# Ordering of the shift-row copies on the Pool engine against its other work in the attention phase

A Trainium2 kernel in raw Bass, reviewed for correctness before it was run.

## The reference

~~~python
import numpy as np
import jax
import jax.numpy as jnp
def _softmax(x, axis=-1):
    return jax.nn.softmax(x, axis=axis)
def _gelu(x):
    return jax.nn.gelu(x, approximate=True)
def _silu(x):
    return jax.nn.silu(x)
def _sigmoid(x):
    return jax.nn.sigmoid(x)
def _layernorm(x, axis=-1, eps=1e-05):
    m = jnp.mean(x, axis=axis, keepdims=True)
    v = jnp.var(x, axis=axis, keepdims=True)
    return (x - m) / jnp.sqrt(v + eps)
def _scatter_add(tgt, idx, src, axis=0):
    return tgt.at[idx].add(src)
def _segment_sum(src, seg, n):
    return jax.ops.segment_sum(src, seg, n)
kernel_name = 'mk_recurrent_d1_jaxref_r4_b70172'
def setup_inputs(seed: int=0):
    np.random.seed(seed)
    _w = jnp.asarray
    def _L0_attn_setup():
        import jax, jax.numpy as jnp
        import numpy as np
        NUM_HEADS = 16
        key = jax.random.key(seed)
        ks = jax.random.split(key, 11)
        B, S, D = (4, 256, 256)
        M = 128
        hd = D // NUM_HEADS
        s = 0.02
        return {'x': jax.random.normal(ks[0], (B, S, D), jnp.float32), 'Wq': jax.random.normal(ks[1], (D, D), jnp.float32) * s, 'bq': jax.random.normal(ks[2], (D,), jnp.float32) * s, 'Wk': jax.random.normal(ks[3], (D, D), jnp.float32) * s, 'bk': jax.random.normal(ks[4], (D,), jnp.float32) * s, 'Wv': jax.random.normal(ks[5], (D, D), jnp.float32) * s, 'bv': jax.random.normal(ks[6], (D,), jnp.float32) * s, 'Wo': jax.random.normal(ks[7], (D, D), jnp.float32) * s, 'bo': jax.random.normal(ks[8], (D,), jnp.float32) * s, 'rel_k': jax.random.normal(ks[9], (2 * M + 1, hd), jnp.float32), 'rel_v': jax.random.normal(ks[10], (2 * M + 1, hd), jnp.float32)}
    _L0_attn_in = _L0_attn_setup()
    def _L0_ffn_setup():
        import jax, jax.numpy as jnp
        import numpy as np
        D = 256
        H = 1024
        E = 8
        B, N = (2, 512)
        key = jax.random.key(seed)
        ks = jax.random.split(key, 5)
        x = jax.random.normal(ks[0], (B, N, D), dtype=jnp.float32)
        W1 = jax.random.normal(ks[1], (E, D, H), dtype=jnp.float32) / np.sqrt(D)
        W2 = jax.random.normal(ks[2], (E, H, D), dtype=jnp.float32) / np.sqrt(H)
        Wg = jax.random.normal(ks[3], (D, E), dtype=jnp.float32) / np.sqrt(D)
        bg = jax.random.normal(ks[4], (E,), dtype=jnp.float32) * 0.01
        return {'x': x, 'W1': W1, 'W2': W2, 'Wg': Wg, 'bg': bg}
    _L0_ffn_in = _L0_ffn_setup()
    _d = {'L0_attn_x': _L0_attn_in['x'], 'L0_attn_Wq': _L0_attn_in['Wq'], 'L0_attn_bq': _L0_attn_in['bq'], 'L0_attn_Wk': _L0_attn_in['Wk'], 'L0_attn_bk': _L0_attn_in['bk'], 'L0_attn_Wv': _L0_attn_in['Wv'], 'L0_attn_bv': _L0_attn_in['bv'], 'L0_attn_Wo': _L0_attn_in['Wo'], 'L0_attn_bo': _L0_attn_in['bo'], 'L0_attn_rel_k': _L0_attn_in['rel_k'], 'L0_attn_rel_v': _L0_attn_in['rel_v'], 'L0_ffn_W1': _L0_ffn_in['W1'], 'L0_ffn_W2': _L0_ffn_in['W2'], 'L0_ffn_Wg': _L0_ffn_in['Wg'], 'L0_ffn_bg': _L0_ffn_in['bg']}
    _x0 = _d['L0_attn_x']
    _d['L0_attn_x'] = jax.random.normal(jax.random.fold_in(jax.random.key(seed), 1), (2, 2048, 256), dtype=_x0.dtype)
    del _x0
    return _d
def reference(L0_attn_x, L0_attn_Wq, L0_attn_bq, L0_attn_Wk, L0_attn_bk, L0_attn_Wv, L0_attn_bv, L0_attn_Wo, L0_attn_bo, L0_attn_rel_k, L0_attn_rel_v, L0_ffn_W1, L0_ffn_W2, L0_ffn_Wg, L0_ffn_bg):
    def _L0_attn_ref(x, Wq, bq, Wk, bk, Wv, bv, Wo, bo, rel_k, rel_v):
        import jax, jax.numpy as jnp
        import numpy as np
        NUM_HEADS = 16
        B, S, D = x.shape
        H = NUM_HEADS
        hd = D // H
        M = (rel_k.shape[0] - 1) // 2
        def proj(W, b):
            return (x @ W.T + b).reshape(B, S, H, hd).transpose(0, 2, 1, 3)
        q = proj(Wq, bq)
        k = proj(Wk, bk)
        v = proj(Wv, bv)
        r = jnp.arange(S)
        idx = jnp.clip(r[None, :] - r[:, None], -M, M) + M
        rpk = rel_k[idx]
        rpv = rel_v[idx]
        content = jnp.einsum('bhqd,bhkd->bhqk', q, k)
        relative = jnp.einsum('bhqd,qkd->bhqk', q, rpk)
        scores = (content + relative) / jnp.sqrt(jnp.float32(hd))
        w = jax.nn.softmax(scores, axis=-1)
        out = jnp.einsum('bhqk,bhkd->bhqd', w, v) + jnp.einsum('bhqk,qkd->bhqd', w, rpv)
        out = out.transpose(0, 2, 1, 3).reshape(B, S, D)
        return out @ Wo.T + bo
    def _L0_ffn_ref(x, W1, W2, Wg, bg):
        import jax, jax.numpy as jnp
        import numpy as np
        D = 256
        H = 1024
        E = 8
        B, N = (2, 512)
        b, n, d = x.shape
        e = Wg.shape[1]
        xf = x.reshape(b * n, d)
        logits = xf @ Wg + bg
        one_hot = jax.nn.one_hot(jnp.argmax(logits, axis=-1), e, dtype=x.dtype)
        h = jax.nn.gelu(jnp.einsum('td,edh->eth', xf, W1), approximate=True)
        y = jnp.einsum('eth,ehd->etd', h, W2)
        out = jnp.einsum('etd,te->td', y, one_hot)
        return out.reshape(b, n, d)
    x = L0_attn_x
    xn = _layernorm(x, axis=-1)
    s = _L0_attn_ref(xn, L0_attn_Wq, L0_attn_bq, L0_attn_Wk, L0_attn_bk, L0_attn_Wv, L0_attn_bv, L0_attn_Wo, L0_attn_bo, L0_attn_rel_k, L0_attn_rel_v)
    g = _silu(_L0_ffn_ref(xn, L0_ffn_W1, L0_ffn_W2, L0_ffn_Wg, L0_ffn_bg))
    x = x + s * g
    return x
_drawn_inputs = setup_inputs
def setup_inputs(seed=0):
    import zlib
    import numpy as np
    out = dict(_drawn_inputs(seed))
    spreads = {}
    factors = {'L0_attn_Wq': 4.998,
     'L0_attn_bq': 8.0,
     'L0_attn_Wk': 8.0,
     'L0_attn_bk': 64.0,
     'L0_attn_Wv': 8.0,
     'L0_attn_bv': 25.07,
     'L0_attn_bo': 7.984,
     'L0_attn_rel_k': 4.4,
     'L0_ffn_bg': 7.518}
    for name, (base, spread) in spreads.items():
        noise = np.random.default_rng([zlib.crc32(name.encode()), seed]).standard_normal(out[name].shape)
        drawn = base * np.exp(spread * noise) if base else spread * noise
        out[name] = jnp.asarray(drawn.astype(out[name].dtype))
    for name, factor in factors.items():
        out[name] = (out[name] * factor).astype(out[name].dtype)
    return out
~~~

## The kernel before

This version failed with a data race:

~~~text
RaceCondition: Serialization hazard (Pool instruction with Q7 core 6 writing SBUF partitions 96-111 then Pool instruction with Q7 core 0 writing SBUF partitions 96-111): the earlier instruction is Pool instruction #112 and engine Pool is only synchronized with Pool instructions through #109 when the current instruction issues; two Q7 cores both reading, or both writing, the same 16 SBUF partitions at the same time can corrupt data and hang the Pool engine (seen on trn2 hardware). Make the Pool engine wait for the earlier instruction's completion before it issues the current one.
Earlier instruction:
I-4752 :  PL TensorTensor out=[dt.float32@rel0_set+1:[[2048, 128], [512, 4], [384, 2], [1, 127]]] in=[dt.float32@rel0_set+128:[[2048, 128], [256, 8], [0, 127]], dt.float32@zero_set:[[8, 128], [1, 8], [0, 127]]] op=AluOpType.add  update:S[sides_done]++1
Current instruction:
I-4754 :  PL TensorCopy wait:S[rows_tp]>=1 out=[dt.bfloat16@q_back0_set+196608:[[2048, 6], [128, 4], [1, 32]]] in=[dt.bfloat16@shT_set:[[128, 6], [1, 128]]] 
~~~

Parts that the change does not touch are left out, as marked.

~~~python
from contextlib import ExitStack
import concourse.bass as bass
from concourse import mybir
F32 = mybir.dt.float32
BF16 = mybir.dt.bfloat16
I32 = mybir.dt.int32
ALU = mybir.AluOpType
ACT = mybir.ActivationFunctionType
AX_X = mybir.AxisListType.X
P = 128
B, S, D = 2, 2048, 256
HEADS, HD = 16, 16
NBH = HEADS * B
NB = S // P
TILES = B * S // P
DC = D // P
M = 128
NE, FF = 8, 1024
FC = FF // P
XT = TILES + NE - 1
RING = 3
OUT_ROWS = (TILES + RING) * P
EPS = 1e-5
SCALE = HD ** -0.5
LOWEST = -3.0e38
TERMS = 3
KTERM = (2, 1, 0, 1, 0, 0)
RUNS = (3, 2, 1)
ROWS = sum(RUNS) * HD
SHIFTS = 6
ALLROWS = ROWS + SHIFTS
BAND = 3 * P
RELS = 2 * M + 1
WIN = 4 * P
NEARW = 2 * M
CH = 4
CW = S // CH
LAG_R = 14
LAG_T = 18
LAG_O = LAG_T + 5
def band_blocks(i):
    return [j for j in (i - 1, i, i + 1) if 0 <= j < NB]
def runs(blocks):
    out = []
    for b in blocks:
        if out and out[-1][0] + out[-1][1] == b:
            out[-1][1] += 1
        else:
            out.append([b, 1])
    return out
# ... lines 51 to 53 left out
def chain(eng, sem):
    count = [0]
    def link(ins):
        count[0] += 1
        ins.then_inc(sem, 1)
        eng.wait_ge(sem, count[0])
    return link
def project(nc, io, dram, con, lg_all, pos_i, expert_i):
    CT = 4
    CHUNKS = TILES // CT
    QT = 2 * CT
    PAIRS = CHUNKS // 2
    CTOK = CT * P
    HALF = HEADS // DC
    FIRST, REST = slice(0, QT), slice(QT, TILES)
    STACK_COUNT = 16 * 2 * TERMS
    with ExitStack() as ctx:
        def sb(name, shape, dt):
            return ctx.enter_context(nc.sbuf_tensor(name, shape, dt))
        def sem(name):
            return ctx.enter_context(nc.semaphore(name))
# ... lines 75 to 93 left out
        tp = [ctx.enter_context(nc.psum_tensor(f"tp{i}", [P, 512], F32)) for i in range(2)]
        pq = [ctx.enter_context(nc.psum_tensor(f"pq{i}", [P, 512], F32)) for i in range(2)]
        pv = [ctx.enter_context(nc.psum_tensor(f"pv{i}", [P, 512], F32)) for i in range(2)]
# ... lines 97 to 116 left out
        pr = ctx.enter_context(nc.psum_tensor("pr", [P, 2, TILES * NE], F32))
# ... lines 118 to 157 left out
        with nc.Block() as block:
# ... lines 159 to 217 left out
            def _(dve):
# ... lines 219 to 300 left out
                TE = [P, TILES, NE]
# ... lines 302 to 319 left out
                ET = [P, NE, TILES]
# ... lines 321 to 336 left out
                XE = [P, XT, NE]
# ... lines 338 to 384 left out
            def _(pe):
# ... lines 386 to 392 left out
                def queries_keys(c, half):
                    pe.wait_ge(xT_evac, c * CT + CT)
                    for u in range(4):
                        w = wq if u < 2 else wk
                        wait(pe, qk_evac, c * 4 + u - 1)
                        for d in range(DC):
# ... lines 399 to 417 left out
                    turn(c0, 0)
                    values(c0 - 1, 1)
                    queries_keys(c0, 0)
                    turn(c0 + 1, 1)
                    values(c0, 0)
                queries_keys(CHUNKS - 1, 1)
                values(CHUNKS - 1, 1)
                pe.wait_ge(tri_set, 3)
                pe.wait_ge(oh_ready, 1)
                ohv = oh[:, :, :].rearrange("p t e -> p (t e)")
                nc.tensor.matmul(pr[:, 0, :], before[:, :], ohv, start=True, stop=True)
                nc.tensor.matmul(pr[:, 1, :], ones[:, :], ohv, start=True, stop=True).then_inc(counts_mm, 1)
def attend(nc, io, dram, con, pos_i, slots, attn):
    with ExitStack() as ctx:
        def sb(name, shape, dt):
            return ctx.enter_context(nc.sbuf_tensor(name, shape, dt))
        def sem(name):
            return ctx.enter_context(nc.semaphore(name))
        def two(name, shape, dt):
            return [sb(f"{name}{i}", shape, dt) for i in range(2)]
        q_front = two("q_front", [ROWS, S], BF16)
        k_front = two("k_front", [ROWS, S], BF16)
        q_back = two("q_back", [ALLROWS, S], BF16)
        k_left = two("k_left", [ALLROWS, S], BF16)
        k_right = two("k_right", [ALLROWS, S], BF16)
        rel = two("rel", [P, CH, WIN], F32)
        band = two("band", [P, NB, BAND], F32)
        pwin = two("pwin", [P, CH, NEARW], F32)
        pwin_T = sb("pwin_T", [P, 2, S], F32)
        left_T = sb("left_T", [P, NB, P], F32)
        left_mask = sb("left_mask", [P, P], BF16)
        probs_T = two("probs_T", [P, S], F32)
        v_far = [two(f"v_far{k}", [P, NB, 32], F32) for k in range(2)]
        rv_ends = sb("rv_ends", [P, 2, HD], F32)
        rv_win = sb("rv_win", [P, 2, 32], F32)
        rv_left = sb("rv_left", [P, 32], F32)
        part = sb("part", [P, NB, 3, CH], F32)
        lm = sb("lm", [P, CH, 3], F32)
        rmax = two("rmax", [P, NB], F32)
        negm = two("negm", [P, NB], F32)
        neg_scale = sb("neg_scale", [P, 1], F32)
        rel_ends = two("rel_ends", [P, NB, 3], F32)
        sh = sb("sh", [P, CH, 2], F32)
        shb = two("shb", [P, CH, 32], BF16)
        shT = sb("shT", [P, CH, 32], BF16)
        rden = sb("rden", [P, NB], F32)
        zero = sb("zero", [P, CH, 2], F32)
        empty = sb("empty", [P, XT, 2], I32)
        tok_i = sb("tok_i", [P, TILES, 2], I32)
        outT = pwin_T[:, 0, S - CW:S]
        v_raw = pwin_T[:, 1, S - CW:S - CW + NB * HD].rearrange("p (i d) -> p i d", d=HD)
        ps1 = [ctx.enter_context(nc.psum_tensor(f"ps1_{i}", [P, 512], F32)) for i in range(2)]
        pst = [ctx.enter_context(nc.psum_tensor(f"pst{i}", [P, 512], F32)) for i in range(2)]
        pout = ctx.enter_context(nc.psum_tensor("pout", [P, 512], F32))
        prel = ctx.enter_context(nc.psum_tensor("prel", [P, 512], F32))
        pband = ctx.enter_context(nc.psum_tensor("pband", [P, 512], F32))
        psmall = ctx.enter_context(nc.psum_tensor("psmall", [P, 512], F32))
        pnear = psmall[:, 0:NEARW]
        const_in = sem("const_in")
        const_set = sem("const_set")
        shift_set = sem("shift_set")
        qf_in = [sem(f"qf_in{i}") for i in range(2)]
        kf_in = [sem(f"kf_in{i}") for i in range(2)]
        back_in = [sem(f"back_in{i}") for i in range(2)]
        v_in = sem("v_in")
        v_built = sem("v_built")
        s1_mm = sem("s1_mm")
        s1_used = sem("s1_used")
        r_mm = sem("r_mm")
        r_evac = sem("r_evac")
        ends_done = sem("ends_done")
        sides_done = sem("sides_done")
        rel_out = [sem(f"rel_out{r}") for r in range(4)]
        rel_in = [[sem(f"rel_in{p}{r}") for r in range(4)] for p in range(2)]
        max_link = sem("max_link")
        rmax_ready = sem("rmax_ready")
        negm_ready = sem("negm_ready")
        shift_link = sem("shift_link")
        shift_ready = sem("shift_ready")
        rows_tp = sem("rows_tp")
        rows_copied = sem("rows_copied")
        band_ready = sem("band_ready")
        prob_out = [sem(f"prob_out{r}") for r in range(4)]
        win_in = [sem(f"win_in{i}") for i in range(2)]
        st_mm = sem("st_mm")
        exp_done = sem("exp_done")
        pv_done = sem("pv_done")
        bandT_mm = sem("bandT_mm")
        bandT_evac = sem("bandT_evac")
        winT_mm = sem("winT_mm")
        winT_evac = sem("winT_evac")
        left_ready = sem("left_ready")
        near_pv = sem("near_pv")
        all_pv = sem("all_pv")
        out_evac = sem("out_evac")
        back_mm = sem("back_mm")
        den_ready = sem("den_ready")
        norm_done = sem("norm_done")
        tok_set = sem("tok_set")
        slots_set = sem("slots_set")
        slots_filled = sem("slots_filled")
        x_copied = sem("x_copied")
        slots_in = sem("slots_in")
        class Step:
            def __init__(self, hb, off):
                self.dn, self.s = divmod(off, NB)
                self.hb = hb
                self.par = self.dn % 2
                self.head = hb + self.dn // 2
                self.n = hb * 2 + self.dn
                self.r, self.g = divmod(self.s, CH)
                self.valid = not isinstance(hb, int) or 0 <= self.n < NBH
            def count(self, per, more):
                return self.sum(2 * per, self.dn * per + more)
            def count2(self, per, more):
                return self.sum(per, self.dn // 2 * per + more)
            def sum(self, per, more):
                return self.hb * per + more if more else (self.hb - 1) * per + per
        def at_start(hb):
            return isinstance(hb, int) and hb == 0
        def at_end(hb):
            return isinstance(hb, int) and hb == HEADS - 1
        def loop(step):
            for hb in range(HEADS):
                for off in range(-NB if at_start(hb) else 0, 2 * NB + (LAG_O if at_end(hb) else 0)):
                    step(hb, off)
        def pieces(j, g, gap_right, gap_left):
            blocks = range(CH * g, CH * g + CH)
            sel = dict(right=[i for i in blocks if i <= j - gap_right], left=[i for i in blocks if i >= j + gap_left])
            return [(kind, (at[0] - CH * g) * P, (at[-1] + 1 - CH * g) * P) for kind, at in sel.items() if at]
        def far_pieces(j, g):
            return pieces(j, g, 2, 2)
        def all_pieces(j, g):
            return pieces(j, g, 0, 1)
        def near_columns(j):
            bl = band_blocks(j)
            return bl[0] * P, (bl[-1] + 1) * P
        CONSTS = 20
        with nc.Block() as block:
            @block.sync
            def _(sp):
                def step(hb, off):
                    if at_start(hb) and off == 1 - NB:
                        sp.dma_start(rv_ends[:, 0, :], io["rel_v"][0, :].partition_broadcast(P)).then_inc(const_in, 16)
                        sp.dma_start(rv_ends[:, 1, :], io["rel_v"][2 * M, :].partition_broadcast(P)).then_inc(const_in, 16)
                        sp.wait_ge(const_set, 1)
                        sp.dma_start(rv_win[:, 0, 0:HD], io["rel_v"][0:M, :]).then_inc(const_in, 16)
                        sp.dma_start(rv_win[:, 1, 0:HD], io["rel_v"][M:2 * M, :]).then_inc(const_in, 16)
                        sp.wait_ge(const_set, CONSTS + 3)
                    if off % NB == 0:
                        x = Step(hb, off + NB)
                        if x.valid:
                            wait(sp, s1_mm, x.count(64, -64))
                            load_stack(q_front[x.par], q_tab, 0, x, qf_in[x.par])
                            load_stack(k_front[x.par], k_tab, 1, x, kf_in[x.par])
                    if off % NB == 2:
                        x = Step(hb, off)
                        if x.valid:
                            wait(sp, st_mm, x.count(64, -64))
                            load_stack(q_back[x.par], q_tab, 0, x, back_in[x.par])
                            load_stack(k_left[x.par], k_tab, 1, x, back_in[x.par])
                            load_stack(k_right[x.par], k_tab, 1, x, back_in[x.par])
                    if off % NB == 4:
                        x = Step(hb, off)
                        if x.valid:
                            wait(sp, near_pv, x.count(2, -2))
                            wait(sp, v_built, x.count(1, 0))
                            sp.dma_start(v_raw, v_tab[x.n]).then_inc(v_in, 16)
                    if hb == 1 and off < TILES:
# ... lines 587 to 589 left out
                        sp.dma_start(slots[:, :, :], dram["slots"].rearrange("(t p) k -> p t k", p=P)).then_inc(slots_in, 16)
                    if off % CH != 1:
                        return
                    y = Step(hb, off - 9)
                    if y.valid:
                        sp.wait_ge(band_ready, y.count(16, 4 * y.r + 4))
                        wait(sp, win_in[y.r % 2], y.count(32, 16 * (y.r // 2 + 1) - 32))
                        sp.dma_start(dram["band_p"][y.par, 4 * y.r:4 * y.r + 4].rearrange("s p w -> p s w"),
                                     band[y.par][:, 4 * y.r:4 * y.r + 4, :]).then_inc(prob_out[y.r], 16)
                    x = Step(hb, off + LAG_R - 7)
                    r = x.r
                    if x.valid:
                        sp.wait_ge(rel_out[r], x.count(16, 16))
                        wait(sp, bandT_mm, x.count(16, min(4 * r + 5, NB) - 32))
                        wait(sp, prob_out[r], x.count(16, -16))
                        s0, s1 = 4 * r + (r == 0), 4 * r + 4 - (r == 3)
                        sp.dma_start(band[x.par][:, s0:s1, :], sheared(dram["rel"], x.par, s0, s1 - s0, WIN, WIN - 1, P, BAND)).then_inc(rel_in[x.par][r], 16)
                        if r == 0:
                            sp.dma_start(band[x.par][:, 0, P:BAND], sheared(dram["rel"], x.par, 0, 1, WIN, WIN - 1, 2 * P, BAND - P)[:, 0, :]).then_inc(rel_in[x.par][r], 16)
                        if r == 3:
                            sp.dma_start(band[x.par][:, NB - 1, 0:BAND - P], sheared(dram["rel"], x.par, NB - 1, 1, WIN, WIN - 1, P, BAND - P)[:, 0, :]).then_inc(rel_in[x.par][r], 16)
                    z = Step(hb, off - 13)
                    if z.valid:
                        sp.wait_ge(prob_out[z.r], z.count(16, 16))
                        wait(sp, winT_mm, z.count(16, 4 * z.r + 4 - 8))
                        sp.dma_start(pwin[z.r % 2][:, :, :], sheared(dram["band_p"], z.par, 4 * z.r, 4, BAND, BAND + 1, 0, NEARW)).then_inc(win_in[z.r % 2], 16)
                    x = Step(hb, off + LAG_R - 3)
                    r = x.r
                    if x.valid:
                        sp.wait_ge(sides_done, x.count(4, r + 1))
                        wait(sp, rel_in[x.par][r], x.count2(32 if r in (0, 3) else 16, 0))
                        sp.dma_start(dram["rel"][x.par, 4 * r:4 * r + 4].rearrange("s p w -> p s w"), rel[r % 2][:, :, :]).then_inc(rel_out[r], 16)
                q_tab, k_tab, v_tab = dram["q_terms"], dram["k_terms"], dram["v"]
                x_tok = io["x"].rearrange("b s d -> (b s) d")
                xn_v = dram["xn"].rearrange("(t p) d -> p t d", p=P)
                def load_stack(stack, t, of_keys, x, loaded):
                    row = 0
                    for n in RUNS:
                        first = (TERMS - n) * HD if of_keys else 0
                        sp.dma_start(stack[row:row + n * HD, :], t[x.head, first:first + n * HD, x.par * S:(x.par + 1) * S]).then_inc(loaded, 16)
                        row += n * HD
                def sheared(t, par, s, count, width, step_p, first, length):
                    return bass.AP(tensor=t.tensor, offset=t.offset + (par * NB + s) * P * width + first,
                                   ap=[[step_p, P], [P * width, count], [1, length]])
                loop(step)
                sp.wait_ge(x_copied, 16 * TILES)
                sp.wait_ge(slots_in, 16)
            @block.gpsimd
            def _(pool):
                pool.memset(rv_win[:, :, :], 0.0).then_inc(const_set, 1)
                pool.memset(zero[:, :, :], 0.0).then_inc(const_set, 1)
                pool.memset(part[:, :, :, :], LOWEST).then_inc(const_set, 1)
                for p in range(2):
                    pool.memset(rel_ends[p][:, :, :], 0.0).then_inc(const_set, 1)
                    pool.memset(shb[p][:, :, :], 0.0).then_inc(const_set, 1)
                    pool.memset(rel[p][:, :, 0:1], 0.0).then_inc(const_set, 1)
                    pool.memset(band[p][:, 0, 0:P], 0.0).then_inc(const_set, 1)
                    pool.memset(band[p][:, NB - 1, BAND - P:BAND], 0.0).then_inc(const_set, 1)
                    for v in (v_far[0][p], v_far[1][p]):
                        pool.memset(v[:, :, HD:HD + 1], 1.0)
                        pool.memset(v[:, :, HD + 1:32], 0.0).then_inc(const_set, 1)
                pool.memset(left_mask[:, :], 1.0).then_inc(const_set, 1)
                pool.memset(rv_left[:, :], 0.0).then_inc(const_set, 1)
                pool.memset(neg_scale[:, :], -SCALE).then_inc(const_set, 1)
                pool.wait_ge(const_set, CONSTS)
                pool.affine_select(out=left_mask[:, :], in_=left_mask[:, :], compare_op=ALU.is_gt, fill=0.0, base=0,
                                   pattern=[[1, P]], channel_multiplier=-1).then_inc(const_set, 1)
                pool.wait_ge(const_in, 16 * 4)
                nc.gpsimd.tensor_tensor(rv_left[:, 0:HD], rv_ends[:, 0, :], rv_ends[:, 1, :], ALU.subtract).then_inc(const_set, 1)
                nc.gpsimd.tensor_tensor(rv_win[:, :, 0:HD], rv_win[:, :, 0:HD], rv_ends[:, :, :], ALU.subtract).then_inc(const_set, 1)
                pool.wait_ge(const_set, CONSTS + 3)
                zero_sides = zero[:, :, :].unsqueeze(3).to_broadcast([P, CH, 2, M - 1])
                def copied(dst, src):
                    return nc.gpsimd.tensor_tensor(dst, src, zero[:, :, :], ALU.add)
                def step(hb, off):
                    q = Step(hb, off - 6)
                    if off % CH == 2 and q.valid:
                        pool.wait_ge(rows_tp, q.count(4, q.r + 1))
                        if q.r == 0:
                            wait(pool, st_mm, q.count(64, -64))
                        rows = q_back[q.par][ROWS:ALLROWS, q.r * CW:(q.r + 1) * CW].rearrange("p (g b c) -> p b g c", g=CH, b=P // 32)
                        for b in range(P // 32):
                            ins = nc.gpsimd.tensor_copy(rows[:, b], shT[32 * b:32 * b + SHIFTS, :, :])
                        ins.then_inc(rows_copied, 1)
                    w = Step(hb, off - LAG_T - 1)
                    if w.valid:
                        pool.wait_ge(bandT_evac, w.count(16, w.s + 1))
                        if w.s == 0:
                            wait(pool, all_pv, w.count(1, 0))
                        own = probs_T[w.s % 2][:, w.s * P:(w.s + 1) * P]
                        nc.gpsimd.tensor_tensor(left_T[:, w.s, :], own, left_mask[:, :], ALU.mult).then_inc(left_ready, 1)
                    y = Step(hb, off - 4)
                    if off % CH == 0 and y.valid:
                        g = y.count(4, y.r)
                        k = y.count(20, 5 * y.r)
                        four = slice(4 * y.r, 4 * y.r + 4)
                        t = shb[y.r % 2][:, :, 0:SHIFTS].rearrange("p g (k t) -> p g k t", k=2)
                        pool.wait_ge(rmax_ready, g + 1)
                        wait(pool, rows_tp, y.count(4, y.r - 1))
                        nc.gpsimd.tensor_tensor(sh[:, :, :], rel_ends[y.par][:, four, 0:2],
                                                rmax[y.par][:, four].unsqueeze(2).to_broadcast([P, CH, 2]), ALU.subtract).then_inc(shift_link, 1)
                        pool.wait_ge(shift_link, k + 1)
                        copied(t[:, :, :, 0], sh[:, :, :]).then_inc(shift_link, 1)
                        pool.wait_ge(shift_link, k + 2)
                        nc.gpsimd.tensor_tensor(sh[:, :, :], sh[:, :, :], t[:, :, :, 0], ALU.subtract).then_inc(shift_link, 1)
                        pool.wait_ge(shift_link, k + 3)
                        copied(t[:, :, :, 1], sh[:, :, :]).then_inc(shift_link, 1)
                        pool.wait_ge(shift_link, k + 4)
                        nc.gpsimd.tensor_tensor(sh[:, :, :], sh[:, :, :], t[:, :, :, 1], ALU.subtract).then_inc(shift_link, 1)
                        pool.wait_ge(shift_link, k + 5)
                        copied(t[:, :, :, 2], sh[:, :, :]).then_inc(shift_ready, 1)
                        wait(pool, band_ready, y.count(16, 4 * y.r + 4 - 32))
                        nc.gpsimd.tensor_tensor(negm[y.par][:, four], rmax[y.par][:, four], neg_scale[:, 0:1].to_broadcast([P, CH]),
                                                ALU.mult).then_inc(negm_ready, 1)
                    x = Step(hb, off + LAG_R - 3)
                    if off % CH == 1 and x.valid:
                        pool.wait_ge(r_evac, x.count(16, 4 * x.r + 4))
                        ends = rel[x.r % 2][:, :, M:M + RELS:RELS - 1]
                        copied(rel_ends[x.par][:, 4 * x.r:4 * x.r + 4, 0:2], ends).then_inc(ends_done, 1)
                        sides = rel[x.r % 2][:, :, :].rearrange("p g (b w) -> p g b w", w=M)[:, :, 0:4:3, 1:M]
                        nc.gpsimd.tensor_tensor(sides, ends.unsqueeze(3).to_broadcast([P, CH, 2, M - 1]), zero_sides, ALU.add).then_inc(sides_done, 1)
                    z = Step(hb, off)
                    if off % NB == 9 and z.valid:
                        pool.wait_ge(v_in, z.count(16, 16))
                        wait(pool, all_pv, z.count(1, -1))
                        for k in range(2):
                            ins = nc.gpsimd.tensor_tensor(v_far[k][z.par][:, :, 0:HD], v_raw,
                                                          rv_ends[:, k, :].unsqueeze(1).to_broadcast([P, NB, HD]), ALU.add)
                        ins.then_inc(v_built, 1)
                    if at_start(hb) and off == 0:
                        pool.iota(empty[:, :, 0].rearrange("p (a r) -> p a r", r=RING), pattern=[[0, XT // RING], [P, RING]], base=TILES * P,
                                  channel_multiplier=1).then_inc(tok_set, 1)
                        pool.iota(empty[:, :, 1], pattern=[[0, XT]], base=0, channel_multiplier=0).then_inc(tok_set, 1)
                        for k in range(2):
                            pool.iota(tok_i[:, :, k], pattern=[[P, TILES]], base=0, channel_multiplier=1).then_inc(tok_set, 1)
                        pool.wait_ge(tok_set, 4)
                        pool.dma_start(dram["slots"].rearrange("(t p) k -> p t k", p=P), empty[:, :, :]).then_inc(slots_set, 16)
                    if hb == 1 and off < TILES:
                        if off == 0:
                            pool.wait_ge(slots_set, 16)
                        pool.indirect_dma_start(out=dram["slots"][:, :], out_offset=bass.IndirectOffsetOnAxis(ap=pos_i[:, off:off + 1], axis=0),
                                                in_=tok_i[:, off, :], in_offset=None).then_inc(slots_filled, 16)
                loop(step)
            @block.tensor
            def _(pe):
                def step(hb, off):
                    a = Step(hb, off)
                    t = Step(hb, off - LAG_T)
                    x = Step(hb, off + LAG_R)
                    w = Step(hb, off - LAG_T - 1)
                    o = Step(hb, off - LAG_O)
                    ended = Step(hb, off - LAG_T - 2)
                    def turn_back():
                        pe.wait_ge(out_evac, o.count(1, 1))
                        wait(pe, norm_done, o.count(1, 0))
                        wait(pe, r_evac, x.count(16, x.s + 1) if x.valid else NBH * 16)
                        for r in range(CH):
                            mm = nc.tensor.transpose(prel[:, r * P:(r + 1) * P], pwin_T[:, 0, S - CW + r * P:S - CW + (r + 1) * P], con["ident"][:, :])
                        mm.then_inc(back_mm, 1)
                    def weighted(g, c0, c1, values, probs, first=False):
                        return nc.tensor.matmul(pout[32 * g:32 * g + 32, c0:c1], values, probs, start=first, stop=False, skip_group_check=True)
                    def left_values():
                        for g in range(CH):
                            mm = weighted(g, 0, CW, rv_left[:, :], left_T[:, CH * g:CH * g + CH, :].rearrange("p i c -> p (i c)"))
# ... lines 754 to 758 left out
                    def key_values():
                        if w.s == 0:
                            pe.wait_ge(v_built, w.count(1, 1))
                            wait(pe, out_evac, w.count(1, 0))
                        pe.wait_ge(exp_done, w.count(64, 4 * w.s + 4))
                        pe.wait_ge(bandT_evac, w.count(16, w.s + 1))
                        values = dict(right=v_far[1][w.par], left=v_far[0][w.par])
                        for nth in range(2):
                            for g in range(CH):
# ... lines 768 to 773 left out
                    if t.valid and t.s == 0:
# ... lines 775 to 777 left out
                        pe.wait_ge(back_in[t.par], t.count2(144, 144))
                        pe.wait_ge(rows_copied, t.count(4, 3))
                    for u in range(CH):
                        if a.valid:
# ... lines 782 to 787 left out
                        if t.valid:
                            wait(pe, exp_done, t.count(64, 4 * t.s + u - 1))
                            if t.s == 0 and u == CH - 1:
                                pe.wait_ge(rows_copied, t.count(4, 4))
                            for kind, c0, c1 in far_pieces(t.s, u):
                                k = dict(right=k_right, left=k_left)[kind][t.par]
                                mm = nc.tensor.matmul(pst[u % 2][:, c0:c1], k[:, t.s * P:(t.s + 1) * P], q_back[t.par][:, u * CW + c0:u * CW + c1],
                                                      start=True, stop=True)
                            mm.then_inc(st_mm, 1)
                        if u == 0 and ended.s == NB - 1 and ended.valid:
                            pe.wait_ge(left_ready, ended.count(16, 16))
                            left_values().then_inc(all_pv, 1)
                        if u == 1 and x.valid:
                            if x.s == 0:
                                pe.wait_ge(qf_in[x.par], x.count2(48, 48))
                            wait(pe, r_evac, x.count(16, x.s))
                            if t.s == LAG_O - LAG_T:
                                wait(pe, norm_done, t.count(1, 0))
                            nc.tensor.matmul(prel[:, 0:RELS], q_front[x.par][:, x.s * P:(x.s + 1) * P], con["rel_k"][:, :], start=True, stop=True).then_inc(r_mm, 1)
                        if u == (2 if w.s == 0 else 1) and w.valid:
                            key_values()
                        if u >= 2 and w.s == NB - 1 and w.valid:
# ... lines 810 to 829 left out
            def _(dve):
# ... lines 831 to 838 left out
                def step(hb, off):
                    a = Step(hb, off)
                    i = a.s
                    w = Step(hb, off - LAG_T - 1)
                    last = Step(hb, off - 1)
                    shifted = Step(hb, off - 5)
# ... lines 845 to 858 left out
                    def shift_rows():
                        dve.wait_ge(shift_ready, shifted.count(4, shifted.r + 1))
                        wait(dve, rows_copied, shifted.count(4, shifted.r))
                        nc.vector.transpose(shT[:, :, :].rearrange("p g k -> p (g k)"), shb[shifted.r % 2][:, :, :].rearrange("p g k -> p (g k)")).then_inc(rows_tp, 1)
                    def window():
# ... lines 864 to 866 left out
                        if w.s == NB - CH:
                            wait(dve, back_mm, w.count(1, 0))
                            if Step(hb, off - LAG_T - 1 + NB).valid:
                                dve.wait_ge(v_built, w.count(1, 2))
                        nc.vector.tensor_copy(pwin_T[:, :, w.s * P:(w.s + 1) * P], pnear.rearrange("p (b c) -> p b c", b=2)).then_inc(winT_evac, 1)
                    for u in range(CH):
                        if a.valid and a.g == 0 and u == 0:
                            dve.wait_ge(rel_in[a.par][a.r], a.count2(32 if a.r in (0, 3) else 16, 32 if a.r in (0, 3) else 16))
                        if a.valid:
                            dve.wait_ge(s1_mm, a.count(64, 4 * a.s + u + 1))
# ... lines 877 to 879 left out
                            for kind, sel in [(kind, sel) for kind, sel in parts if sel]:
                                src = ps1[u % 2][:, (sel[0] - CH * u) * P:(sel[-1] + 1 - CH * u) * P]
                                peak = part[:, a.s, kind, u:u + 1]
                                if kind == 2:
                                    b = sel[0] - i + 1
                                    dst = band[a.par][:, a.s, b * P:(b + len(sel)) * P]
                                    ins = nc.vector.tensor_tensor_reduce(dst, src, dst, 1.0, LOWEST, ALU.add, ALU.max, peak)
                                else:
                                    ins = nc.vector.tensor_reduce(peak, src, AX_X, ALU.max)
                            ins.then_inc(s1_used, 1)
                        if u == 0 and w.valid:
                            window()
# ... lines 892 to 906 left out
            def _(act):
                def step(hb, off):
                    ended = Step(hb, off - LAG_T - 2)
                    x = Step(hb, off + LAG_R)
                    t = Step(hb, off - LAG_T)
                    y = Step(hb, off - 5)
                    w = Step(hb, off - LAG_T - 1)
                    def finished():
                        act.wait_ge(all_pv, ended.count(1, 1))
# ... lines 916 to 921 left out
                    def relative():
                        act.wait_ge(r_mm, x.count(16, x.s + 1))
                        if x.g == 0:
                            before = Step(hb, off + LAG_R - 8)
                            wait(act, rel_out[before.r], before.count(16, 16) if before.valid else 0)
                            wait(act, ends_done, x.count(4, x.r - 1))
                        nc.scalar.activation(rel[x.r % 2][:, x.g, M:M + RELS], prel[:, 0:RELS], ACT.Copy).then_inc(r_evac, 1)
                    if w.valid:
                        near_keys()
                    if t.valid:
                        wait(act, pv_done, t.count(16, t.s - 1))
                        wait(act, left_ready, t.count(16, t.s - 1))
                    for u in range(CH):
                        if t.valid:
                            act.wait_ge(st_mm, t.count(64, 4 * t.s + u + 1))
                            for _, c0, c1 in far_pieces(t.s, u):
                                ins = nc.scalar.activation(probs_T[t.s % 2][:, u * CW + c0:u * CW + c1], pst[u % 2][:, c0:c1], ACT.Exp, scale=SCALE)
                            ins.then_inc(exp_done, 1)
                        if u == 0 and ended.s == NB - 1 and ended.valid:
                            finished()
# ... lines 942 to 951 left out
def experts(nc, io, dram, con, attn, expert_i, slots, out):
    SG = 4
    with ExitStack() as ctx:
        def sb(name, shape, dt):
            return ctx.enter_context(nc.sbuf_tensor(name, shape, dt))
        def sem(name):
            return ctx.enter_context(nc.semaphore(name))
# ... lines 959 to 975 left out
        px = ctx.enter_context(nc.psum_tensor("px", [P, 512], F32))
        ph = [ctx.enter_context(nc.psum_tensor(f"ph{i}", [P, 512], F32)) for i in range(2)]
        pt = [ctx.enter_context(nc.psum_tensor(f"pt{i}", [P, 512], F32)) for i in range(2)]
        py = ctx.enter_context(nc.psum_tensor("py", [P, 512], F32))
# ... lines 980 to 1189 left out
def build(nc, io, out):
    def scratch(name, shape, dt):
        return nc.dram_tensor(name, shape, dt, kind="Internal").ap()
    dram = dict(
        q_terms=scratch("q_terms", [HEADS, TERMS * HD, B * S], BF16),
        k_terms=scratch("k_terms", [HEADS, TERMS * HD, B * S], BF16),
        v=scratch("v_pairs", [NBH, P, NB, HD], F32),
        rel=scratch("rel_scores", [2, NB, P, WIN], F32),
        band_p=scratch("band_probs", [2, NB, P, BAND], F32),
# ... lines 1199 to 1202 left out
    with ExitStack() as ctx:
        def sb(name, shape, dt):
            return ctx.enter_context(nc.sbuf_tensor(name, shape, dt))
# ... lines 1206 to 1208 left out
        with ExitStack() as early:
            lg_all = early.enter_context(nc.sbuf_tensor("lg_all", [P, TILES, NE], F32))
            project(nc, io, dram, con, lg_all, pos_i, expert_i)
        attn = sb("attn", [P, NBH, NB, HD], F32)
        slots = sb("slots", [P, XT, 2], I32)
        attend(nc, io, dram, con, pos_i, slots, attn)
        experts(nc, io, dram, con, attn, expert_i, slots, out)
_INS = ["x", "wqT", "wkT", "wvT", "wg", "bq", "bk", "bv", "bg", "rel_kT", "rel_v", "woT", "bo", "w1", "w2"]
def kernel(**inputs):
# ... lines 1218 to 1231 left out
    for name in _INS:
        arr = _np.ascontiguousarray(host[name])
        arrays[f"in_{name}_dram"] = arr
        io[name] = nc.dram_tensor(f"in_{name}_dram", arr.shape, _mybir.dt.from_np(arr.dtype), kind="ExternalInput").ap()
    out = nc.dram_tensor("out_dram", (OUT_ROWS, D), F32, kind="ExternalOutput").ap()
# ... lines 1237 to 1240 left out
~~~

## The change

The Pool engine moves the transposed softmax-shift rows from four partition groups of `shT` into partitions 96–101 of `q_back`, so a Q7 core writes partitions that another core normally owns. The change makes Pool wait for its own preceding instructions before the first copy. It chains the four copies through a new semaphore, `rows_link`, and waits for the last copy before any other Pool work starts. The data movement and arithmetic stay the same.

~~~diff
--- before.py
+++ after.py
@@ -494,8 +494,9 @@
         negm_ready = sem("negm_ready")
         shift_link = sem("shift_link")
         shift_ready = sem("shift_ready")
         rows_tp = sem("rows_tp")
+        rows_link = sem("rows_link")
         rows_copied = sem("rows_copied")
         band_ready = sem("band_ready")
         prob_out = [sem(f"prob_out{r}") for r in range(4)]
         win_in = [sem(f"win_in{i}") for i in range(2)]
@@ -666,12 +667,22 @@
                     if off % CH == 2 and q.valid:
                         pool.wait_ge(rows_tp, q.count(4, q.r + 1))
                         if q.r == 0:
                             wait(pool, st_mm, q.count(64, -64))
+                        left = Step(hb, off - LAG_T - 2)
+                        if left.valid:
+                            pool.wait_ge(left_ready, left.count(16, left.s + 1))
+                        sides = Step(hb, off + LAG_R - 4)
+                        pool.wait_ge(sides_done, sides.count(4, sides.r + 1) if sides.valid else NBH * 4)
+                        if off % NB == 10:
+                            pool.wait_ge(v_built, q.count(1, 1))
                         rows = q_back[q.par][ROWS:ALLROWS, q.r * CW:(q.r + 1) * CW].rearrange("p (g b c) -> p b g c", g=CH, b=P // 32)
                         for b in range(P // 32):
+                            if b > 0:
+                                pool.wait_ge(rows_link, q.count(12, 3 * q.r + b))
                             ins = nc.gpsimd.tensor_copy(rows[:, b], shT[32 * b:32 * b + SHIFTS, :, :])
-                        ins.then_inc(rows_copied, 1)
+                            ins.then_inc(rows_link if b < P // 32 - 1 else rows_copied, 1)
+                        pool.wait_ge(rows_copied, q.count(4, q.r + 1))
                     w = Step(hb, off - LAG_T - 1)
                     if w.valid:
                         pool.wait_ge(bandT_evac, w.count(16, w.s + 1))
                         if w.s == 0:
~~~

## The check

The check is the build for the chip, then a run in the instruction-level simulator with its race detector on. The run must end, and the outputs must be finite and agree with the reference within bounds. The ways it can end:

A. it passes
B. a data race: two accesses to the same memory (SBUF, PSUM or DRAM) that nothing orders, a PSUM bank conflict among them
C. a semaphore race: a wait that different increments can meet, or an increment or clear that is not ordered with a wait and can change what the wait sees
D. deadlock or hang: instructions wait on each other for ever, whether the build finds the cycle, the simulator stops, or the run times out
E. NaN or inf turns up in an output or on the way
F. wrong values: finite, but they differ from the reference by more than the check allows
G. a read of memory that was never written or still holds another tile's data, or an access out of bounds
H. the build refuses the kernel: no space, an operand or instruction that the hardware rules do not allow, or a check of the builder such as low-precision accumulation
I. the chip stops the program with an error

## The review, before the run

**Hazard to close.** `ROWS` is 96, so each copy writes partitions 96–101 from `shT[32 * b:32 * b + SHIFTS]`. The reported pair was the `sides` add (#112) and the b=0 copy, with Pool synchronized only through #109. That number fits: #109 is the last `copied`, known through `shift_ready` and `rows_tp`, and `negm`, `ends` and `sides` follow it. The GPSIMD reference in the Trainium skill says consecutive Pool instructions are no barrier between Q7 cores, so a completion wait is the right tool.

**What can precede a copy.** Copies run at `off % CH == 2`. Step `off-1` issues, in order, the `left_T` multiply, `ends`, `sides`, the two `v_far` adds if `(off-1) % NB == 9`, and in `hb == 1` an indirect DMA.
- `left = Step(hb, off - LAG_T - 2)` is exactly that step's `w`.
- `sides = Step(hb, off + LAG_R - 4)` is exactly that step's `x`.
- `off % NB == 10` catches the `v_far` step. There `q` is five positions behind `z` in the same 16-block, so `q.count(1, 1)` is `z`'s count.

The shift chain and `negm` run at `off-2`, before `sides` or `left` in program order. The `iota` calls at `off == 0` are earlier than the first copy at `off = 6`.

**Counts.**
- hb=0, off=6: `sides` is offset 16, giving 4+1=5. Sides were issued at off −11, −7, −3, 1 and 5, which is five. `left` is offset −14, invalid, and no multiply has been issued.
- off=10: `sides` is 6 and six were issued; `v_built` is 1 and one was issued.
- off=22: `left` has s=2 and waits for 3; the multiplies at off 19, 20 and 21 supply three.
- hb≥1, off=2: q offset −4 waits for `rows_copied` 8·hb. `left` offset −18 waits for 32·hb−17, which is 16n+15 for n=2hb−2.
- hb=15, off 22 to 34: `sides` is invalid, so the wait is 128. The last sides add is at off=17, number 128. `left` is valid there and covers the multiply; off=26 also waits on `v_built`.

**`rows_link`.** It gets three increments per (n, r), 12 per n. Before copy b the wait is 12n+3r+b, which is exactly what copies 0 to b−1 have supplied. `rows_copied` still gets one per (n, r), so the waits in DVE (`shifted.count(4, shifted.r)`) and PE (`t.count(4, 3)`, then 4) keep their meaning.

**After the copies.** `pool.wait_ge(rows_copied, q.count(4, q.r + 1))` stands before the next `left_T` multiply, so no native core-6 write can overlap the last copy.

**Deadlock.** Every new wait is on a semaphore that Pool alone increments, from an instruction already issued, so no new cross-engine edge appears. The r=3 copy at off=18 needs DVE's transpose from step 17, and PE needs it only at `u == CH - 1` of step 18.

**Semaphore races.** Increments of each new wait's semaphore come from one engine in order. One more semaphore brings `attend` to about 63 of the 256 on the core, of which some are reserved.

**Buffers and layout.** `shT` is rewritten only after `rows_copied`. `q_back` rows are rewritten after `st_mm` reaches 64n−64, which covers the use by n−2. `shT[32b+k, g, c]` lands at column 128g+32b+c, matching the 32×32 block transpose. The name `sides` is rebound later only in the `off % CH == 1` branch, so there is no clash.

**Other Pool work.** The other visible Pool compute operates on all 128 partitions, so each core stays on its own 16.

**Least trusted place.** In `hb == 1` an `indirect_dma_start` sits between the last awaited Pool instruction and the b=0 copy, and no wait covers it. It writes DRAM and reads `pos_i`. The b=0 copy reads partitions 0–5, which core 0 owns, and b≥1 is behind `rows_link`, so no conflict is apparent. The remaining risk is code after the old stopping point: the rest of the attention loop and `experts`, much of it not shown.

Chances: A 0.68, B 0.14, C 0.02, D 0.05, E 0.02, F 0.05, G 0.02, H 0.01, I 0.01.

Forecast: A.

## The result

The version failed with a data race.

~~~text
RaceCondition: Serialization hazard (Pool instruction with Q7 core 2 reading SBUF partitions 32-47 then Pool instruction with Q7 core 0 reading SBUF partitions 32-47): the earlier instruction completes at semaphore $195 >= 32 and engine Pool has only waited for $195 >= 0 when the current instruction issues; two Q7 cores both reading, or both writing, the same 16 SBUF partitions at the same time can corrupt data and hang the Pool engine (seen on trn2 hardware). Make the Pool engine wait for the earlier instruction's completion before it issues the current one.
Earlier instruction:
I-4988 :  PL DMACopy out=[dt.int32@slot_tokens_set:[[2, 4992], [1, 2]]] in=[dt.int32@tok_i_set+2:[[64, 128], [1, 2]], dt.int32@pos_i_set+1:[[32, 128], [1, 1]], R[Pool_last_index_4986]] queue=qPoolDynamic mode=Copy oob_is_err=True cce_op=AluOpType.bypass single_packet=False ant_dge_precooked=False  update:S[slots_filled]+=16
Current instruction:
I-4994 :  PL TensorCopy wait:S[rows_link]>=22 out=[dt.bfloat16@q_back1_set+198176:[[2048, 6], [128, 4], [1, 32]]] in=[dt.bfloat16@shT_set+4096:[[128, 6], [1, 128]]]  update:S[rows_link]++1
~~~

## The repair

A later version passed the same check. Against the failing version:

~~~diff
--- before.py
+++ after.py
@@ -669,18 +669,22 @@
                         if q.r == 0:
                             wait(pool, st_mm, q.count(64, -64))
                         left = Step(hb, off - LAG_T - 2)
                         if left.valid:
                             pool.wait_ge(left_ready, left.count(16, left.s + 1))
                         sides = Step(hb, off + LAG_R - 4)
                         pool.wait_ge(sides_done, sides.count(4, sides.r + 1) if sides.valid else NBH * 4)
                         if off % NB == 10:
                             pool.wait_ge(v_built, q.count(1, 1))
+                        if hb == 0:
+                            pool.wait_ge(slots_set, 16)
+                        if hb in (1, 2):
+                            pool.wait_ge(slots_filled, 16 * (TILES if hb == 2 else min(off, TILES)))
                         rows = q_back[q.par][ROWS:ALLROWS, q.r * CW:(q.r + 1) * CW].rearrange("p (g b c) -> p b g c", g=CH, b=P // 32)
                         for b in range(P // 32):
                             if b > 0:
                                 pool.wait_ge(rows_link, q.count(12, 3 * q.r + b))
                             ins = nc.gpsimd.tensor_copy(rows[:, b], shT[32 * b:32 * b + SHIFTS, :, :])
                             ins.then_inc(rows_link if b < P // 32 - 1 else rows_copied, 1)
                         pool.wait_ge(rows_copied, q.count(4, q.r + 1))
                     w = Step(hb, off - LAG_T - 1)
                     if w.valid:
~~~

## Why

**The two instructions.** The earlier one reads `tok_i_set+2` and `pos_i_set+1`. These are `tok_i[:, off, :]` and `pos_i[:, off:off + 1]` with off=1, so it is the `pool.indirect_dma_start` of hb=1, off=1. Each such DMA does `.then_inc(slots_filled, 16)`. Off=0 brings the count to 16 and off=1 to 32, which is the message's `$195 >= 32`.

The current one is a row copy at hb=1, off=2. There `q = Step(hb, off - 6)` has offset −4, so dn=−1, s=12, r=3, par=1 and n=1. For b=1, `q.count(12, 3 * q.r + b)` is 24 − 12 + 10 = 22, the printed `rows_link` wait. The input `shT_set+4096` is row 32 of a 128-wide tile. The output 198176 is 96·2048 + 1536 + 32 in `q_back1`. All three agree on b=1.

**The conflict.** The checker charges the indirect DMA's read of partitions 32–47 to Q7 core 2. The copy writes partitions 96–101 from `shT[32 * b:32 * b + SHIFTS, :, :]`, and the checker charges its read of 32–37 to core 0. The message forbids two cores from both reading one group of 16 partitions at once.

For b=0 no such pair exists. That copy reads 0–5, core 0's own partitions, and the DMA's output is in DRAM. So b=1 is the first copy that can meet the DMA.

**Why nothing orders them.** Before this copy Pool waits on `rows_tp`, `left_ready`, `sides_done` and `rows_link`. The value 22 in `rows_link` is three increments from each of the seven copy groups of hb=0 (off 6, 10, …, 30) plus the b=0 copy. It says those copies are finished and says nothing of a DMA between them. No Pool line shown waits on `slots_filled`, hence `only waited for $195 >= 0`.

The change did not create this pair. The indirect DMA stands in code it leaves alone, and the version before it had no such wait either. That version's run stopped at r=0, b=0 of hb=0, before reaching hb=1. The waits the change added did their work, since the run got past all seven groups of hb=0.

**The repair.** The effective line is `pool.wait_ge(slots_filled, 16 * (TILES if hb == 2 else min(off, TILES)))`. The DMA stands after the copies in a step, so at step off of hb=1 exactly off DMAs have been issued. At off=2 the wait is for 32, the number in the message.

The hb=1 copies end at off=30 with a wait for 480. The DMAs of off=30 and 31 are covered by the hb=2 wait for 16·32 = 512. No more are issued after that, so later hb need nothing. No further DMA on `slots_filled` has been issued while Pool waits, so the total can only be met when every earlier one has finished. This orders the real accesses and is a cure. Two pieces are inert: `min` never acts, since off stays below 32 in hb=1, and the hb=2 waits after the first are already met.

The lines `if hb == 0:` and `pool.wait_ge(slots_set, 16)` concern another transfer, the plain `pool.dma_start` of `empty`. The failing run issued all seven hb=0 groups without that wait and reported nothing about it. They did not remove this fault.

**Not settled.** The message does not say whether core 2's read is of `pos_i` or of `tok_i`. It does not say why off=1 is named when off=0 was not waited for either. Nor does it show why the plain DMA drew no report. The repair without its hb=0 lines was not run.

## On a chip

By the tool message it can do harm: two Q7 cores reading the same 16 partitions at once "can corrupt data and hang the Pool engine (seen on trn2 hardware)". The GPSIMD reference in the Trainium skill supports that nothing but an instruction's own implementation holds one core back while another still works on an earlier Pool instruction; the harm from two simultaneous reads rests on the message alone, and whether these two collide on a given run is not shown.

## The review in hindsight

The review found the right instruction, called it the least trusted place, and then dismissed it: "It writes DRAM and reads `pos_i`. The b=0 copy reads partitions 0–5, which core 0 owns, and b≥1 is behind `rows_link`, so no conflict is apparent."

The b=0 half holds. The second half takes a wait on `rows_link` as a wait for everything issued before the copies. Only copies increment that semaphore, by `ins.then_inc(rows_link if b < P // 32 - 1 else rows_copied, 1)`; the DMA signals `slots_filled`. The review itself wrote that "no wait covers it", and that remained true for b=1 to 3.

The missing step was to set the DMA's SBUF reads over 128 partitions beside the read of `shT` rows 32–37. The earlier failure's message already said that two cores "both reading" is a hazard, so the DMA's output being in DRAM closed nothing.

The remark that other Pool compute keeps "each core" on its own 16 is right for that compute but does not clear the DMA: the row copy is the instruction that leaves its own 16, so every unfinished Pool instruction in which another Q7 core reads the partitions it reads, or writes the partitions it writes, matters. The counts given for `sides_done`, `left_ready`, `v_built` and `rows_link` were right: the failing run got past those it reached, and the later version, which keeps those lines, passed. B received 0.14.

## What to carry to other kernels

When a Pool instruction moves data between partition groups, list every earlier Pool instruction that may still be running, DMAs issued from Pool with SBUF operands included, and name the wait that proves each one finished. A semaphore chained among the moves does not by itself prove that DMAs issued before them finished. Check the Pool work issued after the move in the same way. Compare reads with reads and writes with writes, besides the ordinary reads against writes, for every partition group the move touches and not only the first. A race report names one pair, so after repairing it, repeat the search over the later trips of the loop.
